# A change to a kernel

A Trainium2 kernel in raw Bass. Each change is traced through the code before it is run; then its result is given, and at the end why.

## The inputs

From the reference program:

~~~python
kernel_name = 'mk_adj_ffn_d1_adj_r2_2ec9cd'
~~~

The reference program's inputs, by name, type and shape:

~~~text
x: float32 [4096, 128]
adj: int32 [4096, 4096]
L0_gnn_inlayer2: float32 [4096, 128]
L0_gnn_W: float32 [128, 128]
L0_gnn_b: float32 [128]
L0_gnn_w1: float32 [128]
L0_gnn_b1: float32 [1]
L0_gnn_w2: float32 [128]
L0_gnn_b2: float32 [1]
L0_ffn_gate_w: float32 [128, 8]
L0_ffn_gate_b: float32 [8]
L0_ffn_W1: float32 [8, 128, 256]
L0_ffn_b1: float32 [8, 256]
L0_ffn_W2: float32 [8, 256, 128]
L0_ffn_b2: float32 [8, 128]
~~~

## The kernel

This version passes the check below. Parts that the changes do not touch are left out, as marked.

~~~python
from contextlib import ExitStack
import concourse.bass as bass
from concourse import mybir
P = 128
ALU = mybir.AluOpType
ACT = mybir.ActivationFunctionType
F32 = mybir.dt.float32
F16 = mybir.dt.float16
U8 = mybir.dt.uint8
U32 = mybir.dt.uint32
I32 = mybir.dt.int32
AX_X = mybir.AxisListType.X
RMAX = bass.bass_isa.ReduceOp.max
SLOPE = 0.01
STEEP = 1.0 - SLOPE
LN_EPS = 1e-5
X_SCALE = 1024.0
W_SCALE = 256.0
C_SCALE = 64.0
def gnn_moe_kernel(nc, x, adj, in2, gnn_w, gnn_b, gnn_w1, gnn_b1, gnn_w2, gnn_b2,
                   gate_w, gate_b, W1, b1, W2, b2, shares, out):
    N, D = x.shape
    E, _, H = W1.shape
    NK = N // P
    ST = 512
    NS = N // ST
    TS = ST // P
    Q = 4
    QJ = N // Q
    NB = QJ // P
    PR = 64
    NP = ST // PR
    PS_ = PR // 32
    SLOTS = 4
    CR = 4
    FC = H // P
    LAG = 3
    assert D == P and NS % 2 == 0 and E % 4 == 0 and FC == 2 and NP == 2 * SLOTS
    with ExitStack() as ctx:
        def sb(name, shape, dt=F32):
            return ctx.enter_context(nc.sbuf_tensor(name, shape, dt))
        def sem(name):
            return ctx.enter_context(nc.semaphore(name))
        bank = ctx.enter_context(nc.psum_tensor("bank", [P, 8, 512], F32))
        stage = sb("stage", [P, SLOTS, PS_, QJ], I32)
        maskT = sb("maskT", [P, 2, ST // 32, NB, 32, 4], U8)
        mask = sb("mask", [P, 2, PS_, QJ], U8)
        g_row = sb("g_row", [P, N])
        Y = sb("Y", [P, NK, D])
        x2 = sb("x2", [P, NK, D])
        share1 = sb("share1", [P, N])
        share2 = sb("share2", [P, N])
        share3 = sb("share3", [P, N])
        c = sb("c", [P, CR, ST])
        w1h = sb("w1h", [P, E, H], F16)
        w1l = sb("w1l", [P, E, H], F16)
        w2h = sb("w2h", [P, E * FC, D], F16)
        w2l = sb("w2l", [P, E * FC, D], F16)
        in2_j = share1[:, :].rearrange("p (k d) -> p k d", d=D)
        xin = in2_j
# ... lines 61 to 78 left out
        all_max = sb("all_max", [P, 3])
        tmp = sb("tmp", [P, 8])
        bias_g = sb("bias_g", [P, 1])
        bias_r = sb("bias_r", [P, 1])
# ... lines 83 to 98 left out
        empty = sb("empty", [P, ST], F16)
        all_h = sb("all_h", [P, D + 1], F16)
        all_l = sb("all_l", [P, D + 1], F16)
        rinv = sb("rinv", [P, TS])
        st2 = sb("st2", [P, TS, 6])
        mv2 = sb("mv2", [P, TS, 2])
        sd2 = sb("sd2", [P, TS])
        warm = sb("warm", [P, 1])
        rs2 = sb("rs2", [P, TS])
        xn2 = sb("xn2", [P, TS, D])
        xs = sb("xs", [P, TS, D])
        xown = sb("xown", [P, TS, D])
        gate_sb = sb("gate_sb", [P, E])
        gateb_sb = sb("gateb_sb", [P, E])
        order = sb("order", [P, E])
        b1_sb = sb("b1_sb", [E * FC, P])
        b1T = sb("b1T", [P, E * FC])
        b2_sb = sb("b2_sb", [2 * E, D])
        b2h = sb("b2h", [2 * E, D], F16)
        b2l = sb("b2l", [2 * E, D], F16)
        stage32 = stage[:].rearrange("p a b c -> p (a b c)").bitcast(F32)
        h = stage32[:, 0:2 * FC * ST].rearrange("p (r f t) -> p r f t", r=2, f=FC)
        hw = stage32[:, 2 * FC * ST:4 * FC * ST].rearrange("p (r f t) -> p r f t", r=2, f=FC)
        at32 = maskT[:].rearrange("p a b c d e -> p (a b c d e)").bitcast(F32)
        HR = 4
        hh = at32[:, 0:HR * FC * ST // 2].bitcast(F16).rearrange("p (r f t) -> p r f t", r=HR, f=FC)
        hl = at32[:, HR * FC * ST // 2:HR * FC * ST].bitcast(F16).rearrange("p (r f t) -> p r f t", r=HR, f=FC)
        gr = share1[:, :]
        lg = gr[:, 0:256].rearrange("p (n e) -> p n e", e=E)
        pr = gr[:, 256:512].rearrange("p (n e) -> p n e", e=E)
        code = gr[:, 512:768].rearrange("p (n e) -> p n e", e=E)
        sel1 = gr[:, 768:1024].rearrange("p (n e) -> p n e", e=E)
        sel2 = gr[:, 1024:1280].rearrange("p (n e) -> p n e", e=E)
        rowv = gr[:, 1280:1280 + 4 * NK].rearrange("p (v n) -> p v n", v=4)
        cwT = gr[0:2 * E, 1664:1664 + N // 2].bitcast(F16)
        cwR = gr[:, 3712:3712 + 3 * P].rearrange("p (b t) -> p b t", b=3)
        wb = share3[:, :].rearrange("p (e t) -> p e t", e=E)
        cw16 = gr[:, 1408:1408 + NK * E].bitcast(F16).rearrange("p (n e) -> p n e", e=2 * E)
        y_sb = c[:, 0, :]
        out_sb = c[:, 1, :].rearrange("p (t d) -> p t d", d=D)
        prod1, prod2 = Y, x2
        w_rep = c[:, 2, 0:2 * P].rearrange("p (v d) -> p v d", v=2)
        b_rep = c[:, 2, 2 * P:3 * P]
        G = c[:, 3, 0:2 * D].rearrange("p (v d) -> p v d", v=2)
        small_in = sem("small_in")
        late_in = sem("late_in")
        in2_in = [sem(f"in2_in{i}") for i in range(2)]
        xj_in = sem("xj_in")
        xn_in = sem("xn_in")
# ... lines 148 to 185 left out
        n_ready = sem("n_ready")
        post_step = sem("post_step")
        empty_ready = sem("empty_ready")
        mv2_ready = sem("mv2_ready")
# ... lines 190 to 222 left out
        out_free = sem("out_free")
        def need(eng, s, v):
            if not (isinstance(v, int) and v <= 0):
                eng.wait_ge(s, v)
        def by_chunk(t):
            return t.rearrange("(q b a e) d -> q a b e d", q=Q, b=NB, a=32, e=4)
# ... lines 229 to 232 left out
        ROWS = (1, 2, 5, 6, 7, 0)
        CONV_POOL, CONV_DVE = (0,), (1, 2, 3, 6)
        AHEAD = 8
        ROUTE = ((0, NK - 2 * TS, 0), (NK - 2 * TS, NK, 1))
        BA = (3, 6, 0)
        GROUPS = ((0, 16), (16, NK - 2 * TS), (NK - 2 * TS, NK))
        block = ctx.enter_context(nc.Block())
        @block.sync
        def _(sp):
            half = NB // 2
            def load_adj(s, p):
                need(sp, conv_done, s * NP + p - SLOTS + 1)
                for q in range(Q):
                    sp.dma_start(stage[32 * q:32 * q + 32, p % SLOTS], adj_v[s * NP + p, q]).then_inc(adj_in[p % SLOTS], 16)
            for b in (0, half):
                for q in range(Q):
                    sp.dma_start(dst_k(in2_j, q)[:, b:b + half],
                                 by_chunk(in2)[q].rearrange("a b e d -> a b (e d)")[:, b:b + half]).then_inc(in2_in[b // half], 16)
            load_adj(0, 0)
            for q in range(Q):
                sp.dma_start(dst_k(x_j, q), by_chunk(x)[q].rearrange("a b e d -> a b (e d)")).then_inc(xj_in, 16)
            for p in range(1, NP):
                load_adj(0, p)
            for p in range(SLOTS):
                load_adj(1, p)
            sp.wait_ge(f2_made, 2)
            sp.dma_start(x2[:], x.rearrange("(n p) d -> p n d", p=P)).then_inc(xn_in, 16)
            for p in range(SLOTS, NP):
                load_adj(1, p)
            for p in range(SLOTS):
                load_adj(2, p)
            sp.wait_ge(y_rows, NK + 1)
            sp.wait_ge(xin_made, 1)
            sp.dma_start(w1raw, W1.rearrange("e d f -> d e f")).then_inc(w_in, 16)
            sp.dma_start(w2raw, W2.rearrange("e (c f) d -> f (e c) d", c=FC)).then_inc(w_in, 16)
            for p in range(SLOTS, NP):
                load_adj(2, p)
            with sp.Fori(3, NS) as s:
                for p in range(NP):
                    load_adj(s, p)
            def share_out(g):
                n0, n1 = GROUPS[g]
                sp.wait_ge(cwr_copied, g + 1)
                sp.dma_start(shares.rearrange("e (n p) -> n e p", p=P)[n0:n1],
                             cwR[0:(n1 - n0) * E, g]).then_inc(shares_out, 16)
            def share_in(st, half):
                es = slice(half * E // 2, (half + 1) * E // 2)
                src = shares[es, bass.ds(st * ST, ST)].rearrange("(a e) t -> a e t", a=1).to_broadcast([P, E // 2, ST])
                sp.dma_start(wb[:, es], src).then_inc(wb_in[half], 16)
            def store(st):
                sp.wait_ge(out_added, st + 1)
                sp.dma_start(out_v[st], out_sb).then_inc(out_free, 16)
            def next_shares(st, half):
                sp.wait_ge(hw_done, (st - 1) * E + (half + 1) * E // 2)
                share_in(st, half)
            sp.wait_ge(wsplit, 2)
            share_out(0)
            share_out(1)
            sp.wait_ge(shares_out, 32)
            share_in(0, 0)
            share_in(0, 1)
            next_shares(1, 0)
            next_shares(1, 1)
            next_shares(2, 0)
            store(0)
            next_shares(2, 1)
            share_out(2)
            sp.wait_ge(shares_out, 48)
            with sp.Fori(3, NS) as st:
                next_shares(st, 0)
                store(st - 2)
                next_shares(st, 1)
            store(NS - 2)
            store(NS - 1)
            sp.wait_ge(out_free, 16 * NS + 1)
        @block.gpsimd
        def _(pool):
            pool.memset(ident[:], 0.0).then_inc(pool_step, 1)
            pool.memset(all_rows[:, D:D + 1], float(N))
            for e in range(E):
                pool.memset(order[:, e:e + 1], float(E - e))
            pool.wait_ge(pool_step, 1)
            pool.affine_select(out=ident[:], in_=ident[:], compare_op=ALU.not_equal, fill=1.0, base=0,
                               pattern=[[-1, P]], channel_multiplier=1).then_inc(pool_step, 1)
            pool.wait_ge(pool_step, 2)
            pool.tensor_copy(ident16[:], ident[:])
            pool.tensor_copy(back[:, 0:D - 1], ident[:, 0:D - 1])
            pool.tensor_scalar(back[:, D - 1:D], ident[:, D - 1:D], -1.0, None, ALU.add)
            pool.tensor_copy(back[:, D:D + 1], ident[:, D - 1:D]).then_inc(pool_step, 1)
            pool.wait_ge(pool_step, 3)
            pool.drain().then_inc(pool_const, 1)
            pool.wait_ge(g_copied, 1)
            for n in range(2):
# ... lines 326 to 329 left out
            for p in CONV_POOL:
                pool.wait_ge(adj_in[p % SLOTS], 64 * (p // SLOTS + 1))
                pool.tensor_scalar(mask[:, p % 2], stage[:, p % SLOTS], 0.0, None, ALU.is_gt).then_inc(conv_done, 1)
            pool.wait_ge(pmax_ready, 1)
            pool.partition_all_reduce(all_max[:], part_max[:], P, RMAX).then_inc(amax_ready, 1)
# ... lines 335 to 350 left out
            def split(n, raw, hi, lo):
                pool.wait_ge(w_in, 32)
                pool.tensor_scalar(raw, raw, W_SCALE, None, ALU.mult).then_inc(w_step, 1)
                pool.wait_ge(w_step, 2 * n + 1)
                pool.tensor_copy(hi, raw).then_inc(w_step, 1)
                pool.wait_ge(w_step, 2 * n + 2)
                pool.tensor_tensor(lo, raw, hi, ALU.subtract).then_inc(wsplit, 1)
            def post(s):
                own = x2[:, bass.ds(s * TS, TS), :]
                pool.tensor_copy(xown[:], own)
                pool.drain()
                pool.wait_ge(att_ready, s + 1)
                pool.tensor_tensor(xs[:], xn2[:], xown[:], ALU.add).then_inc(xs_ready, 1)
                pool.tensor_tensor(own, xn2[:], xown[:], ALU.add).then_inc(x2_kept, 1)
                pool.drain()
# ... lines 366 to 369 left out
            split(1, w2raw, w2h[:], w2l[:])
            with pool.Fori(2, NS - 1) as s:
                post(s)
            pool.wait_ge(xs_ready, NS)
            pool.tensor_copy(x2[:, (NS - 1) * TS:NS * TS, :], xs[:]).then_inc(x2_kept, 1)
        @block.scalar
        def _(act):
# ... lines 377 to 384 left out
            for n, (dst, src) in enumerate(small):
                if len(src.shape) == 3:
                    src = src.rearrange("p a e -> p (a e)")
                act.dma_start(dst, src).then_inc(small_in if n < 4 else late_in, 16)
            def convert(s, p):
                act.wait_ge(adj_in[p % SLOTS], 64 * (s * 2 + p // SLOTS + 1))
                need(act, turned, s * NP + p - 1)
                act.activation(mask[:, p % 2], stage[:, p % SLOTS], ACT.Sigmoid, bias=sig_bias[:],
                               scale=1000.0).then_inc(conv_done, 1)
# ... lines 394 to 411 left out
            def post_a(s, par):
                act.wait_ge(c_used, s * NK + NK)
                act.activation(oT[:], bank[:, par, :], ACT.Copy).then_inc(oT_copied, 1)
            def post_b(s):
                act.wait_ge(rinv_ready, s + 1)
                for t in range(TS):
                    ins = act.activation(xn2[:, t], sums[:, t // 2, t % 2, 0:D], ACT.Copy, scale=rinv[:, t:t + 1])
                ins.then_inc(att_ready, 1)
            def post_std(s):
                act.wait_ge(mv2_ready, s + 1)
                act.activation(sd2[:], mv2[:, :, 1], ACT.Sqrt, bias=eps[:]).then_inc(sd2_ready, 1)
            def post_c(s):
                if not (isinstance(s, int) and s == NS - 1):
                    act.wait_ge(x2_kept, s + 1)
                act.wait_ge(nmr_ready, s + 1)
                for t in range(TS):
                    ins = act.activation(xn2[:, t], xs[:, t], ACT.Identity, bias=nmr[:, t:t + 1], scale=rs2[:, t:t + 1])
                ins.then_inc(xn2_ready, 1)
            def post_d(s):
                act.wait_ge(xt_ready, s + 1)
                act.activation(xh[:, bass.ds(s * ST, ST)], bank[:, 5, :], ACT.Copy, scale=X_SCALE).then_inc(xh_ready, 1)
            def route_exp(n0, n1, r):
                act.wait_ge(lgd_ready, r + 1)
                act.activation(pr[:, n0:n1], lg[:, n0:n1], ACT.Exp).then_inc(pr_ready, 1)
            def route_copy(n0, n1, r):
                for g in (2,) if r else (0, 1):
                    rows = (GROUPS[g][1] - GROUPS[g][0]) * E
                    act.wait_ge(cwr_ready, 3 if r else 2)
                    act.activation(cwR[0:rows, g], bank[0:rows, 4, P * g:P * g + P], ACT.Copy).then_inc(cwr_copied, 1)
                for n in range(n0, n1, 8):
                    m = min(8, n1 - n)
                    src = bank[0:2 * E, 7 if r else BA[n // 8], 0:m * P // 2].bitcast(F16)
                    act.wait_ge(cwt_ready, n // 8 + 1)
                    act.activation(cwT[:, P * n:P * (n + m)], src, ACT.Copy).then_inc(cwt_copied, 1)
            def supertile(s, par, first=False, last=False):
                for p in range(NP):
                    if first:
                        for k in range(AHEAD + 4 * p, min(AHEAD + 4 * p + 4, NK)):
                            act.activation(Y[:, k, 0:D - 1], x_j[:, k, 0:D - 1], ACT.Identity, bias=nmru[:, k:k + 1],
                                           scale=ru[:, k:k + 1]).then_inc(y_rows, 1)
                    if not last:
                        convert(s + 1, p)
                    if p == 0 and not first:
                        post_a(s - 1, 1 - par)
                    if last and p == 0:
                        route_exp(*ROUTE[0])
                    if p == 2 and not first:
                        post_b(s - 1)
                    if p == 3 and not first:
                        post_std(s - 1)
                    if p == 4 and not first:
                        post_c(s - 1)
                    if p == 5 and not first:
                        post_d(s - 1)
            for p in range(NP):
                if p not in CONV_DVE + CONV_POOL:
                    act.wait_ge(conv_done, p)
                    convert(0, p)
            act.wait_ge(y_rows, AHEAD + 1)
            supertile(0, 0, first=True)
            with act.Fori(0, NS // 2 - 1) as i:
                supertile(i * 2 + 1, 1)
                supertile(i * 2 + 2, 0)
            supertile(NS - 1, 1, last=True)
            route_copy(*ROUTE[0])
            act.activation(warm[:], eps[:], ACT.Gelu)
            post_a(NS - 1, 1)
            def gelu(j, e):
                for f in range(FC):
                    act.wait_ge(h_ready, FC * j + f + 1)
                    if f == 0:
                        need(act, hw_done, j - 1)
                    act.activation(h[:, e % 2, f], bank[:, 2 * ((e + 1) % 2) + f, :], ACT.Gelu,
                                   bias=b1T[:, FC * e + f:FC * e + f + 1],
                                   scale=1.0 / (X_SCALE * W_SCALE)).then_inc(gelu_done, 1)
            def high(j, e):
                act.wait_ge(hw_done, j + 1)
                need(act, ffn2_done, j + 1 - HR)
                act.activation(hh[:, e % HR], hw[:, e % 2], ACT.Copy).then_inc(hh_done, 1)
            def copy_y(st):
                act.wait_ge(ffn2_done, (st + 1) * E)
                act.activation(y_sb, bank[:, 6, :], ACT.Copy, scale=1.0 / (C_SCALE * W_SCALE)).then_inc(y_copied, 1)
            def experts(st, first=False, second=False):
                for e in range(E):
                    if e == LAG and not first:
                        copy_y(st - 1)
                    gelu(st * E + e, e)
                    if e or not first:
                        high(st * E + e - 1, (e - 1) % E)
                    if first and e == 3:
                        post_std(NS - 1)
                    if first and e == 4:
                        post_c(NS - 1)
                    if first and e == 5:
                        post_d(NS - 1)
                    if second and e == 1:
                        route_exp(*ROUTE[1])
                    if second and e == 6:
                        route_copy(*ROUTE[1])
            experts(0, first=True)
            experts(1, second=True)
            with act.Fori(2, NS) as st:
                experts(st)
            high(NS * E - 1, E - 1)
            copy_y(NS - 1)
        @block.vector
        def _(dve):
            steps = [0, 0]
            def link(ins):
                steps[0] += 1
                ins.then_inc(dve_step, 1)
                dve.wait_ge(dve_step, steps[0])
            dve.memset(ones[:], 1.0)
            dve.memset(sig_bias[:], -500.0)
            link(dve.memset(eps[:], LN_EPS))
            dve.drain().then_inc(dve_const, 1)
            dve.wait_ge(small_in, 64)
            B1 = 5 * NK // 8
            dve.tensor_scalar(w_rep[:, 0], ones[:], w_col[:, 0:1], None, ALU.mult)
            dve.tensor_scalar(w_rep[:, 1], ones[:], w_col[:, 1:2], None, ALU.mult)
            dve.tensor_scalar(b_rep, ones[:], b_col[:], None, ALU.mult).then_inc(brep_done, 1)
            dve.wait_ge(gc_done, 1)
            dve.tensor_copy(G, bank[:, 4, 0:2 * D].rearrange("p (v d) -> p v d", v=2)).then_inc(g_copied, 1)
            dve.wait_ge(g_copied, 1)
            for n in range(2):
                part = slice(n * NK // 2, (n + 1) * NK // 2)
# ... lines 538 to 545 left out
            def turn(s, p, par):
                dve.wait_ge(conv_done, s * NP + p + 1)
                dve.transpose(at32v[:, par, PS_ * p:PS_ * p + PS_, :].rearrange("p s w -> p (s w)"),
                              mask32[:, p % 2]).then_inc(turned, 1)
            def convert(p):
                dve.wait_ge(adj_in[p % SLOTS], 64 * (p // SLOTS + 1))
                need(dve, turned, p - 1)
                dve.wait_ge(conv_done, p)
                dve.tensor_scalar(mask[:, p % 2], stage[:, p % SLOTS], 0.0, None, ALU.is_gt).then_inc(conv_done, 1)
            def stats(k0, k1):
                for k in range(k0, k1):
                    ins = dve.bn_stats(st1[:, k], x_j[:, k])
                return ins
# ... lines 559 to 561 left out
            dve.wait_ge(f2_made, 2)
            link(dve.tensor_scalar(nf2[:], f2_col[:], -1.0, None, ALU.mult))
            dve.tensor_reduce(part_max[:, 0:1], f1_col[:], AX_X, ALU.max)
            dve.tensor_reduce(part_max[:, 1:2], f2_col[:], AX_X, ALU.max)
# ... lines 566 to 569 left out
            tt = lambda o, a, b, op: dve.tensor_tensor(o, a, b, op)
            link(tt(tmp[:, 0:1], c12[:, 0:1], c12[:, 1:2], ALU.add))
            tt(tmp[:, 1:2], tmp[:, 0:1], F2, ALU.add)
            link(tt(tmp[:, 2:3], F2, NF2, ALU.add))
            link(tt(tmp[:, 3:4], tmp[:, 1:2], F1, ALU.add))
            link(tt(tmp[:, 4:5], tmp[:, 3:4], tmp[:, 2:3], ALU.max))
            link(dve.tensor_scalar(tmp[:, 5:6], tmp[:, 4:5], STEEP, None, ALU.mult))
            dve.scalar_tensor_tensor(bias_g[:], tmp[:, 1:2], STEEP, tmp[:, 5:6], ALU.mult, ALU.subtract)
            dve.scalar_tensor_tensor(bias_r[:], F2, STEEP, tmp[:, 5:6], ALU.mult, ALU.subtract)
            dve.tensor_scalar(bias_u[:], F2, -1.0, None, ALU.mult).then_inc(bias_ready, 1)
            link(stats(B1, NK))
            for k in range(NK):
# ... lines 582 to 596 left out
            def row_chunk(k):
                dve.tensor_scalar(Y[:, k, 0:D - 1], x_j[:, k, 0:D - 1], mv1[:, k, 0:1], ru[:, k:k + 1],
                                  ALU.subtract, ALU.mult).then_inc(y_rows, 1)
# ... lines 600 to 605 left out
            POST = 3
            def post_0(s):
                dve.wait_ge(oT_copied, s + 1)
                dve.tensor_scalar(empty[:], oT[:], 0.0, None, ALU.is_equal).then_inc(empty_ready, 1)
            def post_a(s):
                dve.wait_ge(n_ready, s + 1)
                dve.reciprocal(rinv[:].rearrange("p (b t) -> p b t", b=2), sums[:, :, :, D]).then_inc(rinv_ready, 1)
            def post_sum(s):
                dve.wait_ge(rinv_ready, s + 1)
                for t in range(TS):
                    ins = dve.scalar_tensor_tensor(xs[:, t], sums[:, t // 2, t % 2, 0:D], rinv[:, t:t + 1],
                                                   x2[:, s * TS + t], ALU.mult, ALU.add)
                ins.then_inc(xs_ready, 1)
            def post_b(s, n):
                if n == 0:
                    dve.wait_ge(xs_ready, s + 1)
                    for t in range(TS):
                        ins = dve.bn_stats(st2[:, t], xs[:, t])
                    ins.then_inc(post_step, 1)
                if n == 1:
                    for t in range(TS):
                        ins = dve.bn_aggr(mv2[:, t], st2[:, t])
                    ins.then_inc(mv2_ready, 1)
                if n == 2:
                    dve.wait_ge(sd2_ready, s + 1)
                    dve.reciprocal(rs2[:], sd2[:]).then_inc(post_step, 1)
                if n == 3:
                    dve.scalar_tensor_tensor(nmr[:], mv2[:, :, 0], -1.0, rs2[:], ALU.mult, ALU.mult).then_inc(nmr_ready, 1)
            def post_c(s):
                cols = bass.ds(s * ST, ST)
                dve.wait_ge(xh_ready, s + 1)
                dve.scalar_tensor_tensor(xl[:, cols], bank[:, 5, :], X_SCALE, xh[:, cols], ALU.mult,
                                         ALU.subtract).then_inc(xl_ready, 1)
            def post_d(s):
                halves = bank[:, 7, 0:2 * TS * E].rearrange("p (t v e) -> p t v e", v=2, e=E)
                dve.wait_ge(lgp_ready, s + 1)
                dve.scalar_tensor_tensor(lgl[:], halves[:, :, 1], 1.0 / (X_SCALE * W_SCALE),
                                         gateb_sb[:].unsqueeze(1).to_broadcast([P, TS, E]),
                                         ALU.mult, ALU.add).then_inc(post_step, 1)
                dve.wait_ge(post_step, s * POST + POST)
                dve.scalar_tensor_tensor(lg[:, bass.ds(s * TS, TS), :], halves[:, :, 0], 1.0 / (X_SCALE * W_SCALE),
                                         lgl[:], ALU.mult, ALU.add).then_inc(lg_kept, 1)
            def route_a(n0, n1, r):
                dve.wait_ge(lg_kept, NS - 2 * (1 - r))
                L = lg[:, n0:n1, :]
                link(dve.tensor_reduce(rowv[:, 0, n0:n1], L, AX_X, ALU.max))
                tt(L, L, rowv[:, 0, n0:n1].unsqueeze(2).to_broadcast([P, n1 - n0, E]), ALU.subtract).then_inc(lgd_ready, 1)
            def route_b(n0, n1, r):
                L, Pr, code_, s1, s2 = (t[:, n0:n1, :] for t in (lg, pr, code, sel1, sel2))
                row = lambda v: rowv[:, v, n0:n1]
                tok = lambda v: row(v).unsqueeze(2).to_broadcast([P, n1 - n0, E])
                def mark(ins):
                    steps[0] += 1
                    ins.then_inc(dve_step, 1)
                    return steps[0]
                dve.wait_ge(pr_ready, r + 1)
                dve.tensor_reduce(row(1), Pr, AX_X, ALU.add)
                done = mark(dve.tensor_reduce(row(2), Pr, AX_X, ALU.max))
                for chosen, t in ((s1, Pr), (s2, L)):
                    yield
                    dve.wait_ge(dve_step, done)
                    done = mark(tt(code_, t, tok(2), ALU.is_equal))
                    yield
                    dve.wait_ge(dve_step, done)
                    done = mark(tt(code_, code_, order[:].unsqueeze(1).to_broadcast([P, n1 - n0, E]), ALU.mult))
                    yield
                    dve.wait_ge(dve_step, done)
                    done = mark(dve.tensor_reduce(row(3), code_, AX_X, ALU.max))
                    yield
                    dve.wait_ge(dve_step, done)
                    done = mark(tt(chosen, code_, tok(3), ALU.is_equal))
                    if chosen is s1:
                        yield
                        dve.wait_ge(dve_step, done)
                        done = mark(dve.scalar_tensor_tensor(L, s1, -2.0, Pr, ALU.mult, ALU.add))
                        yield
                        dve.wait_ge(dve_step, done)
                        done = mark(dve.tensor_reduce(row(2), L, AX_X, ALU.max))
                yield
                dve.wait_ge(dve_step, done)
                dve.reciprocal(row(0), row(1))
                done = mark(tt(s1, s1, s2, ALU.add))
                yield
                dve.wait_ge(dve_step, done)
                done = mark(tt(Pr, Pr, s1, ALU.mult))
                yield
                dve.wait_ge(dve_step, done)
                done = mark(dve.scalar_tensor_tensor(Pr, Pr, C_SCALE, tok(0), ALU.mult, ALU.mult))
                yield
                dve.wait_ge(dve_step, done)
                done = mark(dve.tensor_copy(cw16[:, n0:n1, 0:E], Pr))
                yield
                dve.wait_ge(dve_step, done)
                tt(cw16[:, n0:n1, E:2 * E], Pr, cw16[:, n0:n1, 0:E], ALU.subtract).then_inc(cw_ready, 1)
            ROUTE_STEPS = 16
            BN = (12, 13, 17, 18)
            def supertile(s, par, first=False, last=False):
                router = route_b(*ROUTE[0])
                for k in range(NK):
                    if k == 0:
# ... lines 706 to 708 left out
                    need(dve, c_used, s * NK + k - CR + 1)
                    if not first and k in (BN[1], BN[3]):
                        dve.wait_ge(post_step, (s - 1) * POST + (1 if k == BN[1] else 2))
                    dve.scalar_tensor_tensor(
                        c[:, k % CR].rearrange("p (s i) -> p s i", i=32),
                        g_row[:, bass.ds(s * ST, ST)].rearrange("p (s i) -> p s i", i=32), r_col[:, k:k + 1],
                        at[:, par, :, k // 4, k % 4, :], ALU.max, ALU.mult).then_inc(c_ready, 1)
                    if k % 4 == 3 and not last:
                        turn(s + 1, k // 4, 1 - par)
                    if not first and k == 5:
                        post_0(s - 1)
                    if not first and k == 8:
                        post_a(s - 1)
                    if not first and k in BN:
                        post_b(s - 1, BN.index(k))
                    if not first and k == 25:
                        post_c(s - 1)
                    if not first and k == 30:
                        post_d(s - 1)
                    if first and k == 16:
                        dve.wait_ge(late_in, 16 * 7)
                        link(dve.tensor_scalar(gate_hl[:, 0:E], gate_sb[:], W_SCALE, None, ALU.mult))
                        dve.scalar_tensor_tensor(gate_hl[:, E:2 * E], gate_sb[:], W_SCALE, gate_hl[:, 0:E], ALU.mult,
                                                 ALU.subtract).then_inc(gate_split, 1)
                        link(dve.tensor_scalar(b2h[:], b2_sb[:], W_SCALE, None, ALU.mult))
                        dve.scalar_tensor_tensor(b2l[:], b2_sb[:], W_SCALE, b2h[:], ALU.mult,
                                                 ALU.subtract).then_inc(b2_split, 1)
                    if last and k == 3:
                        route_a(*ROUTE[0])
                    if last and 9 <= k < 9 + ROUTE_STEPS:
                        next(router, None)
                    if first and k == NK - 2:
                        dve.wait_ge(S_ready, 1)
                        dve.wait_ge(xn_in, 16)
                        link(dve.tensor_copy(all_rows[:, 0:D], bank[:, 3, 0:D]))
                        link(dve.tensor_scalar(all_rows[:], all_rows[:], ident[:, D - 1:D], None, ALU.mult))
                        link(dve.tensor_copy(all_h[:], all_rows[:]))
                        dve.tensor_tensor(all_l[:], all_rows[:], all_h[:], ALU.subtract).then_inc(all_ready, 1)
            supertile(0, 0, first=True)
            with dve.Fori(0, NS // 2 - 1) as i:
                supertile(i * 2 + 1, 1)
                supertile(i * 2 + 2, 0)
            supertile(NS - 1, 1, last=True)
            def weigh(j, e, st):
                dve.wait_ge(gelu_done, FC * (j + 1))
                if e % (E // 2) == 0:
                    dve.wait_ge(wb_in[e // (E // 2)], 16 * (st + 1))
                need(dve, hl_done, j - 1)
                dve.tensor_tensor(hw[:, e % 2], h[:, e % 2], wb[:, e].unsqueeze(1).to_broadcast([P, FC, ST]),
                                  ALU.mult).then_inc(hw_done, 1)
            def low(j, e):
                dve.wait_ge(hh_done, j + 1)
                need(dve, ffn2_done, j + 1 - HR)
                dve.tensor_tensor(hl[:, e % HR], hw[:, e % 2], hh[:, e % HR], ALU.subtract).then_inc(hl_done, 1)
            def add_out(st):
                dve.wait_ge(yt_ready, st + 1)
                dve.wait_ge(out_free, st * 16 + 1)
                dve.tensor_tensor(out_sb, bank[:, 5, :].rearrange("p (t d) -> p t d", d=D),
                                  x2[:, bass.ds(st * TS, TS), :], ALU.add).then_inc(out_added, 1)
            def experts(st, first=False, second=False):
                router = route_b(*ROUTE[1])
                for e in range(E):
                    if first and e == 0:
                        post_0(NS - 1)
                    if first and e == 1:
                        post_a(NS - 1)
                        post_sum(NS - 1)
                    weigh(st * E + e, e, st)
                    if e or not first:
                        low(st * E + e - 1, (e - 1) % E)
                    if e == LAG + 1 and not first:
                        add_out(st - 1)
                    if first and e in (2, 3):
                        for n in (0, 1) if e == 2 else (2, 3):
                            if n in (1, 3):
                                dve.wait_ge(post_step, (NS - 1) * POST + (n + 1) // 2)
                            post_b(NS - 1, n)
                    if first and e == 5:
                        post_c(NS - 1)
                    if first and e == 7:
                        post_d(NS - 1)
                        dve.wait_ge(x2_kept, NS)
                    if second and e == 0:
                        route_a(*ROUTE[1])
                    if second and 1 <= e < 5:
                        for _ in range(ROUTE_STEPS // 4):
                            next(router, None)
            dve.memset(tmp[:, 7:8], 0.0).then_inc(out_free, 1)
            experts(0, first=True)
            experts(1, second=True)
            with dve.Fori(2, NS) as st:
                experts(st)
            low(NS * E - 1, E - 1)
            add_out(NS - 1)
        @block.tensor
        def _(pe):
            mm = pe.matmul
            pe.wait_ge(brep_done, 1)
            for v in range(2):
                mm(bank[:, 4, D * v:D * v + D], w_rep[:, v], W_sb[:], start=True, stop=True)
            mm(bank[:, 4, 2 * D:2 * D + 2], b_rep, w_col[:], start=True, stop=True).then_inc(gc_done, 1)
            pe.wait_ge(pool_const, 1)
            pe.wait_ge(late_in, 16 * 7)
            pe.transpose(bank[:, 3, 0:E * FC], b1_sb[:], ident[0:E * FC, 0:E * FC]).then_inc(b1_ready, 1)
            for b in range(NB):
                pe.wait_ge(f1_made, 1 if b < NB // 2 else 2)
                need(pe, grow_ready, b - len(ROWS) + 1)
                for e in range(4):
                    k = 4 * b + e
                    ins = mm(bank[:, ROWS[b % len(ROWS)], P * e:P * e + P], f1_col[:, k:k + 1].to_broadcast([P, P]),
                             ident[:], start=True, stop=True)
                ins.then_inc(f1row_ready, 1)
            def post_a(s):
                pe.wait_ge(oT_copied, s + 1)
                for t in range(TS):
                    mm(sums[:, t // 2, t % 2, 0:D + 1], oT[:, P * t:P * t + P], back[:, 0:D + 1], start=True, stop=False)
                    if t == 0:
                        pe.wait_ge(empty_ready, s + 1)
                    mm(sums[:, t // 2, t % 2, 0:D + 1], empty[:, P * t:P * t + P], all_h[:], start=False, stop=False)
                    ins = mm(sums[:, t // 2, t % 2, 0:D + 1], empty[:, P * t:P * t + P], all_l[:], start=False, stop=True)
                ins.then_inc(n_ready, 1)
            def post_b(s):
                pe.wait_ge(xn2_ready, s + 1)
                for t in range(TS):
                    ins = pe.transpose(bank[:, 5, P * t:P * t + P], xn2[:, t], ident[:])
                ins.then_inc(xt_ready, 1)
            def post_c(s):
                pe.wait_ge(xl_ready, s + 1)
                for t in range(TS):
                    toks = bass.ds(s * ST + P * t, P)
                    dst = bank[:, 7, 2 * E * t:2 * E * t + 2 * E]
                    mm(dst, xh[:, toks], gate_hl[:], start=True, stop=False)
                    ins = mm(dst[:, 0:E], xl[:, toks], gate_hl[:, 0:E], start=False, stop=True)
                ins.then_inc(lgp_ready, 1)
            def route(n0, n1, r):
                pe.wait_ge(cw_ready, r + 1)
                for g in (2,) if r else (0, 1):
                    a, b = GROUPS[g]
                    pe.transpose(bank[0:(b - a) * E, 4, P * g:P * g + P],
                                 pr[:, a:b, :].rearrange("p n e -> p (n e)"), ident[:]).then_inc(cwr_ready, 1)
                for n in range(n0, n1, 8):
                    m = min(8, n1 - n)
                    dst = bank[0:2 * E, 7 if r else BA[n // 8], :].bitcast(F16)
                    for t in range(m):
                        ins = pe.transpose(dst[:, P * t:P * t + P], cw16[:, n + t], ident16[:])
                    ins.then_inc(cwt_ready, 1)
            def supertile(s, par, first=False, last=False):
                for k in range(NK):
                    if first:
# ... lines 858 to 860 left out
                    if first and k == NK - 8:
                        pe.wait_ge(xin_sum, 1)
                        pe.wait_ge(gate_split, 1)
                        mm(bank[:, 3, 0:D], ones[:], xin[:, 0], start=True, stop=True).then_inc(S_ready, 1)
                    if not first and k == 4:
                        post_a(s - 1)
                    if not first and k == 19:
                        post_b(s - 1)
                    if not first and k == 24:
                        post_c(s - 1)
                    if last and k == 25:
                        route(*ROUTE[0])
            pe.wait_ge(b1_copied, 1)
            pe.wait_ge(grow_ready, NB)
            supertile(0, 0, first=True)
            pe.wait_ge(all_ready, 1)
            with pe.Fori(0, NS // 2 - 1) as i:
                supertile(i * 2 + 1, 1)
                supertile(i * 2 + 2, 0)
            supertile(NS - 1, 1, last=True)
            pe.wait_ge(wsplit, 2)
            pe.wait_ge(b2_split, 1)
            def ffn1(j, e, st):
                cols = bass.ds(st * ST, ST)
                need(pe, gelu_done, FC * (j - 1))
                for f in range(FC):
                    wh, wl = w1h[:, e, P * f:P * f + P], w1l[:, e, P * f:P * f + P]
                    dst = bank[:, 2 * ((e + 1) % 2) + f, :]
                    mm(dst, wh, xh[:, cols], start=True, stop=False)
                    mm(dst, wh, xl[:, cols], start=False, stop=False)
                    mm(dst, wl, xh[:, cols], start=False, stop=True).then_inc(h_ready, 1)
            def ffn2(j, e, st):
                dst = bank[:, 6, :]
                if e == 0:
                    need(pe, y_copied, st)
                pe.wait_ge(hl_done, j + 1)
                for f in range(FC):
                    wh, wl, r = w2h[:, FC * e + f], w2l[:, FC * e + f], e % HR
                    mm(dst, wh, hh[:, r, f], start=(e == 0 and f == 0), stop=False)
                    mm(dst, wh, hl[:, r, f], start=False, stop=False)
                    ins = mm(dst, wl, hh[:, r, f], start=False, stop=(e == E - 1 and f == FC - 1))
                ins.then_inc(ffn2_done, 1)
                if e == 0:
                    cols = bass.ds(st * ST, ST)
                    mm(dst, b2h[:], cwT[:, cols], start=False, stop=False)
                    mm(dst, b2l[:], cwT[:, cols], start=False, stop=False)
            def turn_y(st):
                pe.wait_ge(y_copied, st + 1)
                for t in range(TS):
                    ins = pe.transpose(bank[:, 5, P * t:P * t + P], y_sb[:, P * t:P * t + P], ident[:])
                ins.then_inc(yt_ready, 1)
            def experts(st, first=False, second=False):
                for e in range(E):
                    if first and e == 0:
                        pe.wait_ge(cwt_copied, len(BA))
                    if first and e == 1:
                        post_a(NS - 1)
                    ffn1(st * E + e, e, st)
                    if e >= LAG:
                        ffn2(st * E + e - LAG, e - LAG, st)
                    elif not first:
                        ffn2(st * E + e - LAG, e - LAG + E, st - 1)
                    if e == LAG and not first:
                        turn_y(st - 1)
                    if first and e == 5:
                        post_b(NS - 1)
                    if first and e == 6:
                        post_c(NS - 1)
                    if second and e == 5:
                        route(*ROUTE[1])
            experts(0, first=True)
            experts(1, second=True)
            with pe.Fori(2, NS) as st:
                experts(st)
            for e in range(E - LAG, E):
                ffn2((NS - 1) * E + e, e, NS - 1)
            turn_y(NS - 1)
_INS = ["x", "adj", "L0_gnn_inlayer2", "L0_gnn_W", "L0_gnn_b", "L0_gnn_w1", "L0_gnn_b1", "L0_gnn_w2", "L0_gnn_b2",
        "L0_ffn_gate_w", "L0_ffn_gate_b", "L0_ffn_W1", "L0_ffn_b1", "L0_ffn_W2", "L0_ffn_b2"]
def kernel(**inputs):
    import numpy as np
    import concourse.bacc as bacc
    from concourse.bass_utils import run_bass_kernel_spmd
    nc = bacc.Bacc("TRN2", target_bir_lowering=False, num_devices=1)
    arrays, args = {}, []
    for name in _INS:
        a = np.ascontiguousarray(inputs[name])
        arrays[f"in_{name}"] = a
        args.append(nc.dram_tensor(f"in_{name}", a.shape, mybir.dt.from_np(a.dtype), kind="ExternalInput").ap())
    shares = nc.dram_tensor("shares", (inputs["L0_ffn_W1"].shape[0], inputs["x"].shape[0]), F32, kind="Internal").ap()
    out = nc.dram_tensor("out", inputs["x"].shape, F32, kind="ExternalOutput").ap()
    gnn_moe_kernel(nc, *args, shares, out)
    r = run_bass_kernel_spmd(nc, [arrays], core_ids=[0])
    return r.results[0]["out"]
~~~

## The check

Each version is built for the chip and then run in the instruction-level simulator with its race detector on. The run must end, and the outputs must be finite and agree with the reference within bounds. A version can fail by a data race, a semaphore race, a deadlock, NaN or inf, wrong values, a read of memory that it has not written, or a refusal by the build. The simulator fills memory that was never written with NaN and refuses most reads of bytes that still belong to an earlier tile. The race detector takes semaphore waits and drains, with what follows from them, as order. Queue order serves between TensorE's matmuls and transposes, except in the row-tile case below; on another engine it does not order a compute instruction's write after an earlier compute instruction's read, whatever the distance. It also counts as data races, when nothing orders them, two engines on one PSUM bank and 32-partition quadrant, reads included; two matmuls from different row tiles of one tiling mode into one bank and quadrant; and two Pool instructions in which different Q7 cores both read or both write the same 16 partitions, the cores being counted from each operand's start partition. A wait on an engine's compute instruction covers its earlier compute instructions. Most reads of SBUF or PSUM bytes last written under another tensor's name are refused, padding included.

## Change 1, to the kernel above

~~~diff
--- before.py
+++ after.py
@@ -33,6 +33,7 @@
     PS_ = PR // 32
     SLOTS = 4
     CR = 4
+    PEELED = 3
     FC = H // P
     LAG = 3
     assert D == P and NS % 2 == 0 and E % 4 == 0 and FC == 2 and NP == 2 * SLOTS
@@ -120,7 +121,7 @@
         h = stage32[:, 0:2 * FC * ST].rearrange("p (r f t) -> p r f t", r=2, f=FC)
         hw = stage32[:, 2 * FC * ST:4 * FC * ST].rearrange("p (r f t) -> p r f t", r=2, f=FC)
         at32 = maskT[:].rearrange("p a b c d e -> p (a b c d e)").bitcast(F32)
-        HR = 4
+        HR = 8
         hh = at32[:, 0:HR * FC * ST // 2].bitcast(F16).rearrange("p (r f t) -> p r f t", r=HR, f=FC)
         hl = at32[:, HR * FC * ST // 2:HR * FC * ST].bitcast(F16).rearrange("p (r f t) -> p r f t", r=HR, f=FC)
         gr = share1[:, :]
@@ -296,9 +297,12 @@
             next_shares(2, 0)
             store(0)
             next_shares(2, 1)
+            next_shares(3, 0)
+            store(1)
+            next_shares(3, 1)
             share_out(2)
             sp.wait_ge(shares_out, 48)
-            with sp.Fori(3, NS) as st:
+            with sp.Fori(4, NS) as st:
                 next_shares(st, 0)
                 store(st - 2)
                 next_shares(st, 1)
@@ -491,26 +495,27 @@
             def copy_y(st):
                 act.wait_ge(ffn2_done, (st + 1) * E)
                 act.activation(y_sb, bank[:, 6, :], ACT.Copy, scale=1.0 / (C_SCALE * W_SCALE)).then_inc(y_copied, 1)
-            def experts(st, first=False, second=False):
+            def experts(st):
                 for e in range(E):
-                    if e == LAG and not first:
+                    now = (st, e) if isinstance(st, int) else None
+                    if e == LAG and not (now and st == 0):
                         copy_y(st - 1)
                     gelu(st * E + e, e)
-                    if e or not first:
+                    if now != (0, 0):
                         high(st * E + e - 1, (e - 1) % E)
-                    if first and e == 3:
+                    if now == (0, 5):
                         post_std(NS - 1)
-                    if first and e == 4:
+                    if now == (0, 7):
                         post_c(NS - 1)
-                    if first and e == 5:
+                    if now == (1, 1):
                         post_d(NS - 1)
-                    if second and e == 1:
+                    if now == (1, 6):
                         route_exp(*ROUTE[1])
-                    if second and e == 6:
+                    if now == (2, 6):
                         route_copy(*ROUTE[1])
-            experts(0, first=True)
-            experts(1, second=True)
-            with act.Fori(2, NS) as st:
+            for st in range(PEELED):
+                experts(st)
+            with act.Fori(PEELED, NS) as st:
                 experts(st)
             high(NS * E - 1, E - 1)
             copy_y(NS - 1)
@@ -765,38 +770,42 @@
                 dve.wait_ge(out_free, st * 16 + 1)
                 dve.tensor_tensor(out_sb, bank[:, 5, :].rearrange("p (t d) -> p t d", d=D),
                                   x2[:, bass.ds(st * TS, TS), :], ALU.add).then_inc(out_added, 1)
-            def experts(st, first=False, second=False):
-                router = route_b(*ROUTE[1])
+            router = route_b(*ROUTE[1])
+            def experts(st):
                 for e in range(E):
-                    if first and e == 0:
+                    now = (st, e) if isinstance(st, int) else None
+                    if now == (0, 0):
                         post_0(NS - 1)
-                    if first and e == 1:
+                    if now == (0, 1):
                         post_a(NS - 1)
                         post_sum(NS - 1)
                     weigh(st * E + e, e, st)
-                    if e or not first:
+                    if now != (0, 0):
                         low(st * E + e - 1, (e - 1) % E)
-                    if e == LAG + 1 and not first:
+                    if e == LAG + 1 and not (now and st == 0):
                         add_out(st - 1)
-                    if first and e in (2, 3):
-                        for n in (0, 1) if e == 2 else (2, 3):
-                            if n in (1, 3):
-                                dve.wait_ge(post_step, (NS - 1) * POST + (n + 1) // 2)
-                            post_b(NS - 1, n)
-                    if first and e == 5:
+                    if now == (0, 3):
+                        post_b(NS - 1, 0)
+                    if now == (0, 4):
+                        dve.wait_ge(post_step, (NS - 1) * POST + 1)
+                        post_b(NS - 1, 1)
+                    if now == (0, 6):
+                        post_b(NS - 1, 2)
+                        dve.wait_ge(post_step, (NS - 1) * POST + 2)
+                        post_b(NS - 1, 3)
+                    if now == (1, 2):
                         post_c(NS - 1)
-                    if first and e == 7:
+                    if now == (1, 4):
                         post_d(NS - 1)
                         dve.wait_ge(x2_kept, NS)
-                    if second and e == 0:
+                    if now == (1, 5):
                         route_a(*ROUTE[1])
-                    if second and 1 <= e < 5:
+                    if now and (1, 7) <= now <= (2, 4):
                         for _ in range(ROUTE_STEPS // 4):
                             next(router, None)
-            dve.memset(tmp[:, 7:8], 0.0).then_inc(out_free, 1)
-            experts(0, first=True)
-            experts(1, second=True)
-            with dve.Fori(2, NS) as st:
+            for st in range(PEELED):
+                experts(st)
+            with dve.Fori(PEELED, NS) as st:
                 experts(st)
             low(NS * E - 1, E - 1)
             add_out(NS - 1)
@@ -909,28 +918,29 @@
                 for t in range(TS):
                     ins = pe.transpose(bank[:, 5, P * t:P * t + P], y_sb[:, P * t:P * t + P], ident[:])
                 ins.then_inc(yt_ready, 1)
-            def experts(st, first=False, second=False):
+            def experts(st):
                 for e in range(E):
-                    if first and e == 0:
+                    now = (st, e) if isinstance(st, int) else None
+                    if now == (0, 0):
                         pe.wait_ge(cwt_copied, len(BA))
-                    if first and e == 1:
+                    if now == (0, 1):
                         post_a(NS - 1)
                     ffn1(st * E + e, e, st)
                     if e >= LAG:
                         ffn2(st * E + e - LAG, e - LAG, st)
-                    elif not first:
+                    elif not (now and st == 0):
                         ffn2(st * E + e - LAG, e - LAG + E, st - 1)
-                    if e == LAG and not first:
+                    if now == (1, 0):
+                        post_b(NS - 1)
+                    if now == (1, 3):
+                        post_c(NS - 1)
+                    if e == LAG and not (now and st == 0):
                         turn_y(st - 1)
-                    if first and e == 5:
-                        post_b(NS - 1)
-                    if first and e == 6:
-                        post_c(NS - 1)
-                    if second and e == 5:
+                    if now == (2, 5):
                         route(*ROUTE[1])
-            experts(0, first=True)
-            experts(1, second=True)
-            with pe.Fori(2, NS) as st:
+            for st in range(PEELED):
+                experts(st)
+            with pe.Fori(PEELED, NS) as st:
                 experts(st)
             for e in range(E - LAG, E):
                 ffn2((NS - 1) * E + e, e, NS - 1)
~~~

### Trace

1. The diff in order.
 - Constants: `PEELED = 3`. `HR` goes from 4 to 8, which resizes the `hh`/`hl` views over `maskT`.
 - sync: `next_shares(3, 0)`, `store(1)`, `next_shares(3, 1)` are unrolled before `share_out(2)`, and the loop starts at 4 (`hw_done`, `wb_in`, `out_added`, `out_free`, `shares_out`).
 - scalar: three peeled supertiles. `post_std` moves to (0,5), `post_c` to (0,7), `post_d` to (1,1), `route_exp` to (1,6), `route_copy` to (2,6).
 - vector: `post_b` is spread over (0,3), (0,4), (0,6). `post_c` moves to (1,2), `post_d` to (1,4), `route_a` to (1,5), and the router runs from (1,7) to (2,4). The line `dve.memset(tmp[:, 7:8], 0.0).then_inc(out_free, 1)` is removed.
 - tensor: `post_b` moves to (1,0), `post_c` to (1,3) ahead of `turn_y`, `route` to (2,5). Banks 4, 5 and 7.

2. Sizes. `code` is 256 wide for NK*E, and `share_in` and the ring modulus fit E = 8, NK = 32, so N = 4096, QJ = 1024, NB = 8, NS = 8. `maskT` has 2·16·8·32·4 = 32768 bytes per partition, or 8192 F32 words. `hh` takes words 0:4096 and `hl` 4096:8192, since HR·FC·ST = 8192. The views end exactly at the tensor's end.

3. Does the larger ring overwrite live mask bytes? `hh` covers parity 0, last read by the c ops of supertile 6. `hl` covers parity 1, read by those of supertile 7. Both writes sit behind `hw_done`. `weigh(0)` waits for `gelu_done` 2, hence for ACT. ACT ran `post_a(NS - 1, 1)` first, which waits `c_used` at NS·NK, and c uses follow the c ops. That closes the aliasing.

4. Ring reuse. Job j writes slot j mod 8. Both `high` and `low` wait `ffn2_done` ≥ j − 7, so job j − 8 has been consumed. For j = 8 that is 1; for j = 63 it is 56. For j below 8 `need` drops the wait, and no earlier tenant exists. PE reads `e % HR` with e = 0..7, the same slot. This closes.

5. Sync order. `next_shares(3, 0)` waits `hw_done` ≥ 20, reached by weigh of (2,3). `store(1)` waits `out_added` ≥ 2, at (2,4). `next_shares(3, 1)` waits 24, at (2,7). `share_out(2)` waits `cwr_copied` ≥ 3, from ACT at (2,6). The loop then runs st = 4..7 with stores 2..5, and the tail stores 6 and 7. Each store occurs once. Shares of tiles 6 and 7 are read only after `shares_out` 48. The order is sound provided `out_added` advances.

6. Postponed work on tile 7.
 - DVE `post_b` n = 0 at (0,3), then a wait of 7·3+1 = 22 and n = 1 at (0,4). ACT `post_std` at (0,5) needs `mv2_ready` 8, given at (0,4).
 - DVE at (0,6) needs `sd2_ready` 8, and waits for `post_step` 23 between the reciprocal and nmr.
 - ACT `post_c` at (0,7) needs `nmr_ready` 8. PE `post_b` at (1,0) needs `xn2_ready` 8. ACT `post_d` at (1,1) needs `xt_ready` 8. DVE `post_c` at (1,2) needs `xh_ready` 8. PE `post_c` at (1,3) needs `xl_ready` 8.
 - Job 10 on DVE needs gelus of job 10, whose ffn1 PE issued at (1,2). No cycle appears here.

7. Bank 5 at (1,3). Could `turn_y(0)` write it while xh or xl is being made? PE `post_c` comes first and waits `xl_ready` 8. That DVE op itself followed `xh_ready` 8, so both readers are finished. Closed.

8. Router. `route_a` at (1,5) follows the `lg_kept` wait of 8. ACT `route_exp` at (1,6) waits `lgd_ready` 2. DVE starts the generator at (1,7), with 6 positions × 4 = 24 calls, more than its steps. `next(router, None)` tolerates the excess. `cw_ready` 2 arrives before PE at (2,5), and `cwr_ready` and `cwt_ready` feed ACT at (2,6). The tile 6 columns of `cwT` are first used in st = 6. Creating the router once outside `experts` suits a generator that spans two supertiles.

9. The removed memset. Which waits went with it? The write to `tmp[:, 7:8]` has no printed reader, but the increment matters. The surviving lines are `dve.wait_ge(out_free, st * 16 + 1)` in `add_out` and `sp.wait_ge(out_free, 16 * NS + 1)` at sync's end. Before the change the sum was 1 + 16·8 = 129, exactly the last wait. Afterwards the printed increments are only those of `store`, 16 each, totalling 128.

10. The first trip of `add_out`. DVE reaches (1,4), with e == LAG + 1 and st = 1, and calls `add_out(0)`. It waits `yt_ready` ≥ 1, which PE `turn_y(0)` provides, then `out_free` ≥ 1. The semaphore's first printed increment is in `store(0)`: `sp.wait_ge(out_added, st + 1)`, so the DMA needs `out_added` ≥ 1. That is incremented only by `add_out(0)`, behind the wait. DVE waits for SP and SP waits for DVE.

11. Can anything else supply the 1? In the Trainium skill's page "DMA: Bandwidth & Descriptors", a DMA's increment accompanies its transfer, and the semaphore wait sits on the issuing sequencer before dispatch. So even the early part of a 16 increment cannot appear while SP is blocked. Some lines are left out, but the old total of 129 matches the old last wait with no further contributor, and the left-out lines are declared untouched. The wait value is the old one, not rebased to `st * 16`.

12. What stops with it. DVE never issues `post_d(NS - 1)` or weigh(13). ACT and PE run a little ahead, then block on `hw_done`, `hl_done` and `gelu_done`. SP stays at `store(0)`.

13. Does a race come earlier? Up to (1,4) the changed accesses are the rings (steps 3 and 4), bank 5 (step 7) and the post chain (step 6), all ordered. `add_out(0)` now precedes the `x2_kept` ≥ 8 wait, but tile 0's x2 was kept before ACT's `post_c(0)`, which waits `x2_kept` 1 and leads on to DVE through `xn2_ready` and `xh_ready`. The binding of `sums` is in left-out lines. Its last reader `post_sum` still sits before `low(0)`, which gates the first `ffn2`.

14. Weighing. The missing `out_free` increment is met on every schedule at `add_out(0)`, and no earlier fault was found. The forecast is a hang: DVE waits for `out_free` 1 while `store(0)` waits for `out_added` 1.

Verdict before the run: it deadlocks (chance of passing: 2 in 100).

### Result

The version deadlocked.

~~~text
DeadlockException: Deadlock detected!
simulate(): machine quiescent with 43 timeline(s) still parked — deadlock:
  core 0 I-1000: parked on SemWait { wait: SyncWait { sync_type: semaphore, id: 178, ant_name: Some("hw_done"), wait_mode: sem_ge_imm, wait_value: Some(14), wait_reg: None }, receive_overhead_ns: 4 }
  core 0 I-2172: parked on SemWait { wait: SyncWait { sync_type: semaphore, id: 185, ant_name: Some("out_free"), wait_mode: sem_ge_imm, wait_value: Some(1), wait_reg: None }, receive_overhead_ns: 7 }
  core 0 I-3354: parked on SemWait { wait: SyncWait { sync_type: semaphore, id: 180, ant_name: Some("hl_done"), wait_mode: sem_ge_imm, wait_value: Some(13), wait_reg: None }, receive_overhead_ns: 29 }
[cut]
~~~

## Trying a fix

Steps 9 to 11 found this. In the message, I-2172 waits for `out_free` 1, which is `add_out(0)`; I-1000 (`hw_done` 14) and I-3354 (`hl_done` 13) wait on work behind it. Restoring the seed also keeps the closing wait of 129 attainable.

~~~diff
--- before.py
+++ after.py
@@ -804,4 +804,5 @@
                         for _ in range(ROUTE_STEPS // 4):
                             next(router, None)
+            dve.memset(tmp[:, 7:8], 0.0).then_inc(out_free, 1)
             for st in range(PEELED):
                 experts(st)
~~~

`out_free` reaches 1 before `add_out(0)`, 17 after `store(0)` and 129 after the last store, as its waits ask. The memset writes the same unread column as before, so it brings no new space or bank. The peeled order, the rings of 8 and the router's 16 steps also recount cleanly. What remains is a race hidden behind the hang, in the moved work on banks 5 and 7 or in left-out lines. Chance of passing: 88 in 100.

The patched version passed the check.

The pass confirms that the restored increment cures the hang and that no fault hid behind it in the check; the patched version was not run on a chip. The larger ring and the peeled schedule stay, and only the memset's removal is given up. Rebasing both waits to `st * 16` and `16 * NS` would be another place to mend, untried. "Unread column" holds for the printed lines; the left-out ones are a guess.

## Why change 1 failed

The rule comes from the code's counts: a wait offset by 1 needs a source for that 1 that does not itself stand behind the wait. Before the change, the memset on DVE, ahead of the first `add_out`, was that source. The Trainium skill's DMA page adds that a semaphore wait holds the issuing sequencer before dispatch, so the blocked store posts nothing.

A chip would hang likewise (not run). The same page also asks that a DMA semaphore be dedicated and 0 at first DMA use. The restored increment departs from that, as the kernel did before the change, and the simulator pass does not settle it.

The trace in hindsight. The forecast was right, by the real cause. Steps 9 to 11 decided it.

Step 12 is false in "block on `hw_done`, `hl_done` and `gelu_done`". ACT completes the gelus of job 14, so `gelu_done` reaches 30, while PE's latest need, `ffn1` of job 15, is 28. Nothing on ACT or PE blocks on `gelu_done`.

Step 11 rested partly on left-out lines, which it said were untouched, and step 13 on the unseen binding of `sums`. The message settles the first. The patched version's pass settles, for the checker, the doubts about the larger ring, bank 5, `sums`, the spread post chain and the router. The trace named no second fault, and the pass shows none.

To carry over. When a change removes an instruction, even one whose data nobody reads, list its semaphore increment and recount every wait on that semaphore. A wait of the form `st * 16 + 1` depends on an initial unit that must still be supplied.
